# A change to a kernel

A Trainium2 kernel in Tile. Each change is traced through the code before it is run; then its result is given, and at the end why.

## The inputs

From the reference program:

~~~python
kernel_name = 'mk_prb_d2_jaxref_r4_4eaf77'
~~~

The reference program's inputs, by name, type and shape:

~~~text
L0_attn_x: float32 [8, 512, 256]
L0_attn_W_qkv: float32 [256, 768]
L0_attn_b_qkv: float32 [768]
L0_ffn_centroids: float32 [8, 256]
L0_ffn_ln_g: float32 [8, 256]
L0_ffn_ln_b: float32 [8, 256]
L0_ffn_w1: float32 [8, 1024, 256]
L0_ffn_b1: float32 [8, 1024]
L0_ffn_w2: float32 [8, 256, 1024]
L0_ffn_b2: float32 [8, 256]
L1_attn_Wqkv_w: float32 [768, 256]
L1_attn_Wqkv_b: float32 [768]
L1_attn_conv_w: float32 [256, 256, 3]
L1_attn_conv_b: float32 [256]
L1_attn_out_w: float32 [256, 256]
L1_attn_out_b: float32 [256]
L1_ffn_U1: float32 [256, 64]
L1_ffn_V1: float32 [64, 1024]
L1_ffn_b1: float32 [1024]
L1_ffn_U2: float32 [1024, 64]
L1_ffn_V2: float32 [64, 256]
L1_ffn_b2: float32 [256]
~~~

## The kernel

This version passes the check below. Parts that the changes do not touch are left out, as marked.

~~~python
from contextlib import ExitStack
import concourse.bass as bass
import concourse.tile as tile
from concourse import mybir
from concourse.bass import IndirectOffsetOnAxis
from concourse.masks import make_identity, make_upper_triangular
from concourse._compat import with_exitstack
F32 = mybir.dt.float32
BF16 = mybir.dt.bfloat16
I32 = mybir.dt.int32
AF = mybir.ActivationFunctionType
ALU = mybir.AluOpType
AX = mybir.AxisListType
ET = mybir.EngineType
PSUM = bass.MemoryType.PSUM
DRAM = bass.MemoryType.DRAM
P = 128
NB = 8
S = 512
D = 256
NC = S // P
NT = NB * NC
HG = 4
HD = 16
PH = 32
NE = 8
FF = 1024
NFC = FF // P
EPS = 1e-5
NEG = -1e30
TB = 256
NBLK = NB * S // TB + NE - 1
RANK = 64
STEPS = 8
LEAD = STEPS + 2
N_LATE = 4
MOE_PER_STEP = 2.5
LAG = 5
O_W1 = 0
O_W2 = O_W1 + 2 * FF
O_G = O_W2 + NFC * D
O_B = O_G + 2
O_B1 = O_B + 2
O_B2 = O_B1 + NFC
ROW = O_B2 + D
class At:
    def __init__(self, t):
        self.t = t
class Work:
    def __init__(self):
        self.due = []
        self.n = 0
        self.stream = iter(())
        self.gate = 0
        self.room = 0.0
    def add(self, earliest, deadline, cost, fn):
        self.due.append((deadline, self.n, earliest, cost, fn))
        self.n += 1
        self.due.sort(key=lambda d: d[:2])
    def before(self, t):
        while self.due and self.due[0][0] <= t:
            _, _, _, cost, fn = self.due.pop(0)
            self.room -= cost
            fn()
    def fill(self, t, per_step):
        self.room = min(self.room + per_step, 2 * per_step)
        while self.room > 0:
            ready = [d for d in self.due if d[2] <= t]
            if ready and ready[0][0] <= t + 4:
                d = ready[0]
            else:
                cost = next(self.stream, None) if self.gate <= t else None
                if isinstance(cost, At):
                    self.gate = cost.t
                    continue
                if cost is not None:
                    self.room -= cost
                    continue
                if not ready:
                    return
                d = ready[0]
            self.due.remove(d)
            self.room -= d[3]
            d[4]()
    def drain(self):
        while self.due:
            self.due.pop(0)[4]()
        for _ in self.stream:
            pass
@with_exitstack
def block_kernel(ctx: ExitStack, tc: tile.TileContext, x, a0_wqk, a0_bqk, a0_wv, a0_bv, cent, experts,
                 a1_wqk, a1_bqk, a1_wv, a1_bv, conv_w, conv_b, out_w, out_b, u1, v1, f_b1, u2, v2, f_b2, out):
    nc = tc.nc
    ctx.enter_context(tc.manual_schedule(engines={ET.PE, ET.DVE, ET.Activation, ET.Pool}))
    xr = x.rearrange("b (c p) d -> b p c d", p=P)
    outr = out.rearrange("b (c p) d -> b p c d", p=P)
    const = ctx.enter_context(tc.tile_pool(name="const", bufs=1))
    big = ctx.enter_context(tc.tile_pool(name="big", bufs=NB))
    work = ctx.enter_context(tc.tile_pool(name="work", bufs=2))
    small = ctx.enter_context(tc.tile_pool(name="small", bufs=4))
    ps_sc = ctx.enter_context(tc.tile_pool(name="ps_sc", bufs=1, space=PSUM))
    ps_av = ctx.enter_context(tc.tile_pool(name="ps_av", bufs=1, space=PSUM))
    ps_mm = ctx.enter_context(tc.tile_pool(name="ps_mm", bufs=3, space=PSUM))
    dram = ctx.enter_context(tc.tile_pool(name="dram", bufs=1, space=DRAM))
    acc = []
    for b in range(NB):
        a = big.tile([P, NC, D], F32, tag="acc", name=f"acc{b}")
        nc.sync.dma_start(out=a, in_=xr[b])
        acc.append(a)
    ident = const.tile([P, P], F32, name="ident")
    make_identity(nc, ident)
    ident_bf = const.tile([P, P], BF16, name="ident_bf")
    nc.vector.tensor_copy(ident_bf, ident)
    mask_t = const.tile([P, P], BF16, name="mask_t")
    nc.gpsimd.memset(mask_t, 0.0)
    nc.gpsimd.affine_select(
        out=mask_t, in_=mask_t, pattern=[[1, P]], compare_op=ALU.is_ge, fill=NEG, base=0, channel_multiplier=-1
    )
    cmask = const.tile([P, S], F32, name="cmask")
    nc.gpsimd.memset(cmask, 0.0)
    nc.gpsimd.affine_select(
        out=cmask[:, S - P :], in_=cmask[:, S - P :], pattern=[[-1, P]], compare_op=ALU.is_ge, fill=NEG, base=0,
        channel_multiplier=1,
    )
    vbuf = []
    def value_buffer(pool):
        v = pool.tile([P, NC, 16, PH], F32, name=f"v{len(vbuf)}")
        nc.gpsimd.memset(v, 0.0)
        nc.gpsimd.memset(v[:, :, :, HD : HD + 1], 1.0)
        vbuf.append(v)
    for _ in range(2):
        value_buffer(const)
    mbuf = []
    for i in range(2):
        m = const.tile([P, NC, 4, PH], F32, name=f"m{i}")
        nc.gpsimd.memset(m, 0.0)
        mbuf.append(m)
    def mm_tile(name):
        return ps_mm.tile([P, 512], F32, tag="mm", name=name)
    class Norms:
        def __init__(self, pool, bs, nm, twice):
            self.bs, self.nm, self.twice = bs, nm, twice
            n = len(bs) * NC
            self.mv = pool.tile([P, n, 2], F32, name=f"mv{nm}", bufs=1)
            self.rs = pool.tile([P, 2 if twice else 1, n], F32, name=f"rs{nm}", bufs=1)
            self.nm_t = pool.tile([P, n], F32, name=f"nm{nm}", bufs=1)
        def stats(self, i):
            src = acc[self.bs[i]]
            st = small.tile([P, NC, 6], F32, tag="st", name=f"st{self.nm}_{i}")
            for c in range(NC):
                nc.vector.bn_stats(st[:, c, :], src[:, c, :])
                nc.vector.bn_aggr(self.mv[:, i * NC + c, :], st[:, c, :])
        def close(self):
            rs = self.rs
            nc.vector.tensor_scalar(rs[:, 0, :], self.mv[:, :, 1], EPS, None, ALU.add)
            if self.twice:
                nc.vector.tensor_scalar(rs[:, 1, :], self.mv[:, :, 1], 1.0 + EPS, EPS * EPS, ALU.mult, ALU.add)
            nc.scalar.activation(rs, rs, AF.Sqrt)
            nc.vector.reciprocal(rs, rs)
            nc.vector.scalar_tensor_tensor(self.nm_t, self.mv[:, :, 0], -1.0, rs[:, 0, :], ALU.mult, ALU.mult)
        def norm(self, i, dst):
            for c in range(NC):
                n = i * NC + c
                nc.scalar.activation(
                    dst[:, c, :], acc[self.bs[i]][:, c, :], AF.Identity, bias=self.nm_t[:, n : n + 1],
                    scale=self.rs[:, 0, n : n + 1],
                )
    def to_features(src, dst, off, k, nm):
        ps = mm_tile(f"tf{nm}_{k}")
        for c in range(NC):
            nc.tensor.transpose(ps[:, c * P : (c + 1) * P], src[:, c, k * P : (k + 1) * P], ident)
        if k == 0:
            nc.vector.tensor_copy(dst[:, k, off : off + S], ps)
        else:
            nc.scalar.copy(dst[:, k, off : off + S], ps)
    def project(w, col, bias, src, dst, nm, eng):
        ps = mm_tile(f"pj{nm}")
        for k in range(2):
            nc.tensor.matmul(
                ps, lhsT=w[:, k, col : col + P], rhs=src[:, k, :], start=(k == 0), stop=(k == 1)
            )
        if eng == "v":
            nc.vector.tensor_scalar(dst, ps, bias, None, ALU.add)
        else:
            nc.scalar.activation(dst, ps, AF.Identity, bias=bias)
    def values(w, bias, src, dst, h, nm):
        ps = mm_tile(f"vl{nm}_{h}")
        for j in range(2):
            c = 2 * h + j
            for k in range(2):
                nc.tensor.matmul(
                    ps[:, j * D : (j + 1) * D],
                    lhsT=src[:, k, c * P : (c + 1) * P],
                    rhs=w[:, k, :],
                    start=(k == 0),
                    stop=(k == 1),
                )
        for j in range(2):
            nc.vector.tensor_tensor(
                dst[:, 2 * h + j, :, 0:HD],
                ps[:, j * D : (j + 1) * D].rearrange("p (h d) -> p h d", d=HD),
                bias.rearrange("p (h d) -> p h d", d=HD),
                ALU.add,
            )
    n_job = [0]
    class Job:
        def __init__(self, nm, causal, scale, v, g, done):
            self.nm, self.causal, self.scale, self.v, self.g, self.done = nm, causal, scale, v, g, done
            self.q = self.k = None
            self.m = mbuf[n_job[0] % 2]
            n_job[0] += 1
            self.e = {}
            self.av = None
            self.qcs = (0, 3, 2, 1) if causal else (0, 1, 2, 3)
        def scores(self, i):
            qc, pr = self.qcs[i // 2], i % 2
            nk = (qc + 1) * P if self.causal else S
            ps = ps_sc.tile([P, 2, S], F32, tag="mx", name=f"mx{self.nm}_{qc}_{pr}")
            mm = [
                lambda h=h: nc.tensor.matmul(
                    ps[:, h % 2, :nk],
                    lhsT=self.q[h * PH : (h + 1) * PH, qc * P : (qc + 1) * P],
                    rhs=self.k[h * PH : (h + 1) * PH, :nk],
                    start=True,
                    stop=True,
                )
                for h in (2 * pr, 2 * pr + 1)
            ]
            def after():
                if not self.causal:
                    nc.vector.tensor_reduce(
                        self.m[:, qc, 2 * pr : 2 * pr + 2, HD : HD + 1], ps[:, :, :nk], AX.X, ALU.max, negate=True
                    )
                    return
                for h in (2 * pr, 2 * pr + 1):
                    junk = l1.tile([P, S], BF16, tag="junk", name=f"jk{self.nm}_{qc}_{h}")
                    nc.vector.tensor_tensor_reduce(
                        out=junk[:, :nk], in0=ps[:, h % 2, :nk], in1=cmask[:, S - nk :], scale=1.0, scalar=-3e38,
                        op0=ALU.add, op1=ALU.max, accum_out=self.m[:, qc, h, HD : HD + 1],
                    )
            return mm, after
        def shift(self):
            ps = mm_tile(f"mt{self.nm}")
            for qc in range(NC):
                nc.tensor.transpose(
                    ps[:, qc * P : (qc + 1) * P], self.m[:, qc, :, :].rearrange("p h r -> p (h r)"), ident
                )
            nc.vector.tensor_tensor(self.q, self.q, ps, ALU.subtract if self.causal else ALU.add)
        def exps(self, i):
            kc, pr = i // 2, 1 - i % 2
            lo = kc * P if self.causal else 0
            ps = ps_sc.tile([P, 2, S], F32, tag="sc", name=f"sc{self.nm}_{kc}_{pr}")
            mm = [
                lambda h=h: nc.tensor.matmul(
                    ps[:, h % 2, lo:],
                    lhsT=self.k[h * PH : (h + 1) * PH, kc * P : (kc + 1) * P],
                    rhs=self.q[h * PH : (h + 1) * PH, lo:],
                    start=True,
                    stop=not self.causal,
                )
                for h in (2 * pr, 2 * pr + 1)
            ]
            def after():
                if self.causal:
                    for h in range(2):
                        nc.tensor.matmul(
                            ps[:, h, lo : lo + P], lhsT=ident_bf, rhs=mask_t, start=False, stop=True
                        )
                e = work.tile([P, 2, S], F32, tag="e", name=f"e{self.nm}_{kc}_{pr}", bufs=4)
                nc.scalar.activation(e[:, :, lo:], ps[:, :, lo:], AF.Exp, scale=self.scale)
                self.e[kc, pr] = e
            return mm, after
        def attend(self, kc):
            if kc == 0:
                self.av = ps_av.tile([P, S], F32, tag="av", name=f"av{self.nm}")
# ... lines 276 to 285 left out
    def run(jobs, work_of, per_step):
        total = STEPS * len(jobs) + LEAD + 2
        for t in range(total):
            work_of.t = t
            work_of.before(t)
            j, i = divmod(t, STEPS)
            mm, after = [], []
            if j < len(jobs):
                m, a = jobs[j].scores(i)
                mm += m
                after.append(a)
            j2, i2 = divmod(t - LEAD, STEPS)
            if 0 <= j2 < len(jobs):
                m, a = jobs[j2].exps(i2)
                mm += m
                after.append(a)
            for f in mm:
                f()
            for f in after:
                f()
            if i == 0 and 0 < j <= len(jobs):
                jobs[j - 1].shift()
            work_of.fill(t, per_step(t))
            j3, i3 = divmod(t - LEAD - 2, STEPS)
            if 0 <= j3 < len(jobs) and i3 % 2 == 0:
                jobs[j3].attend(i3 // 2)
                if i3 // 2 == NC - 1:
                    jobs[j3].done(jobs[j3], t)
        work_of.drain()
    def second_norm(bs, nm, pause):
        norms = Norms(mid, bs, nm, False)
        fgs = {}
        def gather(b):
            fgs[b] = mid.tile([P, NC, D], F32, tag="fg", name=f"fg{b}", bufs=2)
            for c in range(NC):
                t = b * NC + c
                nc.gpsimd.indirect_dma_start(
                    out=fgs[b][:, c, :],
                    out_offset=None,
                    in_=fs_d[:, :],
                    in_offset=IndirectOffsetOnAxis(ap=pos_i[:, t : t + 1], axis=0),
                )
# ... lines 328 to 339 left out
        for i in range(len(bs) + 1):
            if i < len(bs):
                b = bs[i]
                yns[b] = work.tile([P, NC, D], F32, tag="o", name=f"yn{b}")
                norms.norm(i, yns[b])
                nc.gpsimd.tensor_tensor(acc[b], acc[b], ob_sb.unsqueeze(1).to_broadcast([P, NC, D]), ALU.add)
            if i > 0:
                b = bs[i - 1]
                t = big.tile([P, 2, S], F32, tag="xT", name=f"yT{b}")
# ... lines 349 to 352 left out
    xT = []
    pos_i = const.tile([P, NT], I32, name="pos_i")
    alpha = const.tile([P, NT], F32, name="alpha")
    wrow_i = const.tile([P, NBLK], I32, name="wrow_i")
    hs_d = dram.tile([NBLK * TB, D], F32, name="hs_d")
    fs_d = dram.tile([NBLK * TB, D], F32, name="fs_d")
    xT1 = []
    mids = ExitStack()
    mid = mids.enter_context(tc.tile_pool(name="mid", bufs=1, side="right"))
    u1_sb = mid.tile([P, 2, 2, RANK], F32, name="u1_sb")
    v1_sb = mid.tile([P, FF], F32, name="v1_sb")
    v2_sb = mid.tile([P, D], F32, name="v2_sb")
    fb1_sb = mid.tile([P, NFC], F32, name="fb1_sb")
    u2_sb = mid.tile([P, NFC, RANK], F32, name="u2_sb")
    ob_sb = mid.tile([P, D], F32, name="ob_sb")
    def load_ffn():
        for i in range(2):
            r = slice(i * RANK, (i + 1) * RANK)
            nc.sync.dma_start(out=u1_sb[:, :, i, :], in_=u1)
            nc.sync.dma_start(out=v1_sb[r, :], in_=v1)
            nc.sync.dma_start(out=v2_sb[r, :], in_=v2)
        nc.sync.dma_start(out=fb1_sb, in_=f_b1)
        nc.sync.dma_start(out=u2_sb, in_=u2)
    with ExitStack() as l0:
        w0 = l0.enter_context(tc.tile_pool(name="w0", bufs=1))
        q0 = l0.enter_context(tc.tile_pool(name="q0", bufs=3))
        wqk0 = w0.tile([P, 2, 2 * HG * P], F32, name="wqk0")
        nc.scalar.dma_start(out=wqk0, in_=a0_wqk)
        bqk0 = w0.tile([P, 2 * HG], F32, name="bqk0")
        nc.scalar.dma_start(out=bqk0, in_=a0_bqk)
        wv0 = w0.tile([P, 2, D], F32, name="wv0")
        nc.scalar.dma_start(out=wv0, in_=a0_wv)
        bv0 = w0.tile([P, D], F32, name="bv0")
        nc.scalar.dma_start(out=bv0, in_=a0_bv)
        cent_sb = w0.tile([P, 2, NE], F32, name="cent_sb")
        nc.scalar.dma_start(out=cent_sb, in_=cent)
        later = ExitStack()
        pre = later.enter_context(tc.tile_pool(name="pre", bufs=1))
        aff = pre.tile([P, NT, NE], F32, name="aff")
        zeros = pre.tile([P, 2 * D], F32, name="zeros")
        nc.gpsimd.memset(zeros, 0.0)
        hs_z = hs_d.rearrange("(n p r) d -> n p (r d)", p=P, r=2)
        h0 = []
        def first_norm(norms, i):
            b = norms.bs[i]
            xn = work.tile([P, NC, D], F32, tag="o", name=f"xn{b}")
            norms.norm(i, xn)
            h = pre.tile([P, NC, D], F32, tag="h0", name=f"h0_{b}", bufs=NB)
# ... lines 401 to 409 left out
        def first_features(b, xn):
            t = big.tile([P, 2, S], F32, tag="xT", name=f"xT{b}")
            for k in range(2):
                to_features(xn, t, 0, k, f"a{b}")
            xT.append(t)
# ... lines 415 to 428 left out
        def pt(shape, name, tag=None, bufs=1):
            return pre.tile(shape, F32, name=name, tag=tag or name, bufs=bufs)
# ... lines 431 to 530 left out
        class Block:
            def __init__(self, moe, n):
                self.moe, self.n = moe, n
                self.w = moe.tile([P, ROW], F32, tag="w", name=f"w{n}")
                nc.gpsimd.indirect_dma_start(
                    out=self.w[:, :],
                    out_offset=None,
                    in_=experts,
                    in_offset=IndirectOffsetOnAxis(ap=wrow_i[:, n : n + 1], axis=0),
                )
                self.hs = moe.tile([P, TB // P, D], F32, tag="hs", name=f"hs{n}", bufs=1)
                nc.sync.dma_start(
                    out=self.hs, in_=hs_d[n * TB : (n + 1) * TB, :].rearrange("(j p) d -> p j d", p=P)
                )
            def features(self):
# ... lines 546 to 552 left out
                self.hsT = self.moe.tile([P, 2, TB], F32, tag="hsT", name=f"hsT{n}", bufs=1)
# ... lines 554 to 562 left out
            def hidden(self, f2):
                n, w = self.n, self.w
                if f2 == 0:
                    self.hT = self.moe.tile([P, NFC, TB], F32, tag="hT", name=f"hT{n}", bufs=1)
# ... lines 567 to 586 left out
            def output(self, q):
# ... lines 588 to 601 left out
                f = self.moe.tile([P, TB // P, D], F32, tag="f", name=f"f{n}", bufs=1)
# ... lines 603 to 611 left out
        def stream():
# ... lines 613 to 632 left out
            moe = later.enter_context(tc.tile_pool(name="moe", bufs=2, reuse_waits="tile"))
            load_ffn()
            nc.sync.dma_start(out=ob_sb, in_=out_b)
            fb2_sb = work.tile([P, D], F32, tag="og", name="fb2_sb")
# ... lines 637 to 656 left out
        todo = Work()
        def l0_done(job, t):
            tr = work.tile([P, 16, PH], F32, tag="av_sb", name=f"avt{job.nm}")
            nc.vector.transpose(tr, job.av.rearrange("p (a s) -> p s a", s=16))
            rec = small.tile([P, 16, 1], F32, tag="rec", name=f"rec{job.nm}")
            nc.vector.reciprocal(rec, tr[:, :, HD : HD + 1])
            o = work.tile([P, D], F32, tag="og", name=f"og{job.nm}")
            nc.vector.tensor_tensor(
                o.rearrange("p (s d) -> p s d", d=HD), tr[:, :, 0:HD], rec.to_broadcast([P, 16, HD]), ALU.mult
            )
            a = acc[job.b][:, job.g, :]
            nc.gpsimd.tensor_tensor(a, a, o, ALU.add)
        jobs = []
        for b in range(NB):
            for g in range(HG):
                job = Job(f"0_{b}_{g}", False, 1.0, vbuf[b % 2], g, l0_done)
                job.b = b
                jobs.append(job)
        def l0_project(job, which):
            nm = job.nm
            if which == 0:
                job.q = q0.tile([P, S], F32, tag="qT", name=f"q{nm}")
                project(wqk0, job.g * P, bqk0[:, job.g : job.g + 1], xT[job.b], job.q, f"q{nm}", "v")
            else:
                c = HG + job.g
                job.k = q0.tile([P, S], F32, tag="kT", name=f"k{nm}")
                project(wqk0, c * P, bqk0[:, c : c + 1], xT[job.b], job.k, f"k{nm}", "s")
        for i, job in enumerate(jobs):
            t0 = STEPS * i
            for which in range(2):
                todo.add(t0 - 6, t0 - 2 + which, 1.75, lambda job=job, which=which: l0_project(job, which))
            if job.g == 0:
                for h in range(2):
                    todo.add(
                        t0, t0 + LEAD + h, 1.75,
                        lambda job=job, h=h: values(wv0, bv0, xT[job.b], job.v, h, f"0_{job.b}"),
                    )
        norms = Norms(pre, (0,), "a", True)
        norms.stats(0)
        norms.close()
        first_features(0, first_norm(norms, 0))
        todo.stream = stream()
        run(jobs, todo, lambda t: MOE_PER_STEP)
        later.close()
    w1p = ctx.enter_context(tc.tile_pool(name="w1p", bufs=1, reuse_waits="tile"))
    def load(shape, src, name):
        t = w1p.tile(shape, F32, name=name)
        nc.sync.dma_start(out=t, in_=src)
        return t
    bqk1 = load([P, 2 * HG], a1_bqk, "bqk1")
    wqk1 = load([P, 2, 2 * HG * P], a1_wqk, "wqk1")
    wv1 = load([P, 2, D], a1_wv, "wv1")
    bv1 = load([P, D], a1_bv, "bv1")
    cw_sb = load([P, 2, 3, HG * P], conv_w, "cw_sb")
    cb_sb = load([P, HG], conv_b, "cb_sb")
    ow_sb = load([P, 2, D], out_w, "ow_sb")
    with tc.tile_pool(name="ffn", bufs=1, side="right", reuse_waits="tile") as ffn:
        def ffn_in(b):
            ps = mm_tile(f"fp{b}")
            for k in range(2):
                nc.tensor.matmul(
                    ps, lhsT=u1_sb[:, k, :, :].rearrange("p i r -> p (i r)"), rhs=xT1[b][:, k, :],
                    start=(k == 0), stop=(k == 1),
                )
            pT = ffn.tile([P, S], F32, tag="pT", name=f"pT{b}", bufs=2)
            nc.vector.tensor_copy(pT, ps)
            return pT
        def ffn_hidden(b, c2, pT):
            ps = ps_sc.tile([P, 2, S], F32, tag=("mx", "sc")[c2 % 2], name=f"fh{b}_{c2}")
# ... lines 726 to 730 left out
            hT = ffn.tile([P, 2, S], F32, tag="hT", name=f"gT{b}_{c2}", bufs=3)
# ... lines 732 to 737 left out
        def ffn_rank(pq, c2, hT):
            for i in range(2):
                nc.tensor.matmul(
                    pq[i * RANK : (i + 1) * RANK, :], lhsT=u2_sb[:, 2 * c2 + i, :], rhs=hT[:, i, :],
                    start=(c2 == 0), stop=(c2 == NFC // 2 - 1),
                )
        def ffn_out(b, pq):
            qT = ffn.tile([P, S], F32, tag="qT", name=f"fqT{b}", bufs=2)
            nc.vector.tensor_copy(qT, pq)
            for h in range(2):
                ps = mm_tile(f"fy{b}_{h}")
                for j in range(2):
                    c = 2 * h + j
                    nc.tensor.matmul(
                        ps[:, j * D : (j + 1) * D], lhsT=qT[:, c * P : (c + 1) * P], rhs=v2_sb, start=True, stop=True
                    )
                a = acc[b][:, 2 * h : 2 * h + 2, :].rearrange("p c d -> p (c d)")
                nc.vector.tensor_tensor(a, a, ps, ALU.add)
# ... lines 756 to 760 left out
        pq = None
        out_of = None
        for n, (b, c2) in enumerate(pairs):
            next(late, None)
            if c2 == 1 and b + 1 < NB:
                pTs[b + 1] = ffn_in(b + 1)
            if n + 1 < len(pairs):
                nb, nc2 = pairs[n + 1]
                ahead.append((nb, nc2, ffn_hidden(nb, nc2, pTs[nb])))
            _, _, hT = ahead.pop(0)
            if c2 == 0:
                pq = ps_av.tile([P, S], F32, tag="av", name=f"fq{b}")
            ffn_rank(pq, c2, hT)
            if c2 == NFC // 2 - 1:
                ffn_out(b, pq)
    mids.close()
    l1 = ctx.enter_context(tc.tile_pool(name="l1", bufs=2, reuse_waits="tile"))
    q1 = ctx.enter_context(tc.tile_pool(name="q1", bufs=3, reuse_waits="tile"))
    ctxT = []
    for i in range(2):
        t = l1.tile([P, 2, S + 2], F32, tag=f"ctxT{i}", name=f"ctxT{i}", bufs=1)
        nc.gpsimd.memset(t[:, :, 0:1], 0.0)
        nc.gpsimd.memset(t[:, :, S + 1 : S + 2], 0.0)
        ctxT.append(t)
    value_buffer(l1)
    o1 = {}
    todo1 = Work()
    def l1_project(job, which):
        b, g, nm = job.b, job.g, job.nm
        if which == 0:
            job.q = q1.tile([P, S], F32, tag="qT", name=f"q{nm}")
            project(wqk1, g * P, bqk1[:, g : g + 1], xT1[b], job.q, f"q{nm}", "v")
        else:
            job.k = q1.tile([P, S], F32, tag="kT", name=f"k{nm}", bufs=LAG + 4)
            project(wqk1, (HG + g) * P, bqk1[:, HG + g : HG + g + 1], xT1[b], job.k, f"k{nm}", "s")
    def convolve(job, k):
        b, g, nm = job.b, job.g, job.nm
        if k == 0:
            job.ps = mm_tile(f"cv{nm}")
        for tap in range(3):
            nc.tensor.matmul(
                job.ps,
                lhsT=cw_sb[:, k, tap, g * P : (g + 1) * P],
                rhs=ctxT[b % 2][:, k, tap : tap + S],
                start=(k == 0 and tap == 0),
                stop=(k == 1 and tap == 2),
            )
        if k == 1:
            job.q = q1.tile([P, S], F32, tag="qT", name=f"q{nm}")
            nc.vector.tensor_scalar(job.q, job.ps, cb_sb[:, g : g + 1], None, ALU.add)
            job.k = job.first.k
    def to_tokens(job, av_sb):
        ps = mm_tile(f"ot{job.nm}")
        for qc in range(NC):
            nc.tensor.transpose(ps[:, qc * P : (qc + 1) * P], av_sb[:, qc * P : (qc + 1) * P], ident)
        pv = ps.rearrange("p (c h r) -> p c h r", h=4, r=PH)
        rec = small.tile([P, NC, 4, 1], F32, tag="rec", name=f"rec{job.nm}")
        nc.vector.reciprocal(rec, pv[:, :, :, HD : HD + 1])
        nc.vector.tensor_tensor(
            job.o[:, :, 64 * job.g : 64 * job.g + 64].rearrange("p c (h d) -> p c h d", d=HD),
            pv[:, :, :, 0:HD],
            rec.to_broadcast([P, NC, 4, HD]),
            ALU.mult,
        )
    def l1_done(job, t):
        if job.g == 0:
            o1[job.key, job.b] = work.tile([P, NC, D], F32, tag="o", name=f"o{job.nm}")
        job.o = o1[job.key, job.b]
        av_sb = work.tile([P, S], F32, tag="av_sb", name=f"avs{job.nm}")
# ... lines 830 to 838 left out
        cT = l1.tile([P, 2, S], F32, tag="cT", name=f"cT{b}", bufs=1)
        res = l1.tile([P, NC, D], F32, tag="res", name=f"res{b}", bufs=1)
        for k in range(2):
            todo1.add(t + 2, t + 3, 0.5, lambda k=k: to_features(o, cT, 0, k, f"e{b}"))
        def project_out(h):
            ps = mm_tile(f"op{b}_{h}")
            for j in range(2):
                c = 2 * h + j
                for k in range(2):
                    nc.tensor.matmul(
                        ps[:, j * D : (j + 1) * D],
                        lhsT=cT[:, k, c * P : (c + 1) * P],
                        rhs=ow_sb[:, k, :],
                        start=(k == 0),
                        stop=(k == 1),
                    )
            nc.vector.tensor_tensor(
                res[:, 2 * h : 2 * h + 2, :].rearrange("p c d -> p (c d)"),
                acc[b][:, 2 * h : 2 * h + 2, :].rearrange("p c d -> p (c d)"),
                ps,
                ALU.add,
            )
            if h == 1:
                nc.sync.dma_start(out=outr[b], in_=res)
        for h in range(2):
            todo1.add(t + 4, t + 8 + h, 1.75, lambda h=h: project_out(h))
    firsts, jobs = [], []
    def l1_job(key, n):
        b, g = divmod(n, HG)
        job = Job(f"{key}_{b}_{g}", True, 0.25, vbuf[b % 3], g, l1_done)
        job.b, job.key = b, key
        t0 = STEPS * len(jobs)
        jobs.append(job)
        if key == 1:
            firsts.append(job)
            for which in range(2):
                todo1.add(t0 - 6, t0 - 2 + which, 1.75, lambda which=which: l1_project(job, which))
            if g == 0:
                for h in range(2):
                    todo1.add(
                        t0, t0 + LEAD + h, 1.75, lambda h=h: values(wv1, bv1, xT1[b], job.v, h, f"1_{b}")
                    )
        else:
            job.first = firsts[n]
            ready = STEPS * jobs.index(firsts[b * HG + HG - 1]) + LEAD + STEPS + 3
            for k in range(2):
                todo1.add(max(t0 - 6, ready), t0 - 3 + k, 2.6, lambda k=k: convolve(job, k))
    for n in range(NB * HG + LAG):
        if n < NB * HG:
            l1_job(1, n)
        if n >= LAG:
            l1_job(2, n - LAG)
    run(jobs, todo1, lambda t: 0.9)
def _heads(a, np):
    out = np.zeros((*a.shape[:-1], 16, PH), a.dtype)
    out[..., :HD] = a.reshape(*a.shape[:-1], 16, HD)
    return out.reshape(*a.shape[:-1], 16 * PH)
def _rows(a):
    return a.reshape(2, P, -1).transpose(1, 0, 2)
def _layout(i, np):
    def qkv(w, b):
        kb = _heads(b[D : 2 * D], np).reshape(16, PH)
        kb[:, HD] = 1
        wqk = np.concatenate([_heads(w[:, :D], np), _heads(w[:, D : 2 * D], np)], axis=1)
        bqk = np.concatenate([_heads(b[:D], np).reshape(HG, P), kb.reshape(HG, P)], axis=0)
        return _rows(wqk), bqk.T, _rows(w[:, 2 * D :]), wide(b[2 * D :])
    def wide(a):
        return np.broadcast_to(a[None, :], (P, a.shape[0]))
    g = {k: np.asarray(v) for k, v in i.items()}
    a0 = qkv(g["L0_attn_W_qkv"], g["L0_attn_b_qkv"])
    a1 = qkv(g["L1_attn_Wqkv_w"].T, g["L1_attn_Wqkv_b"])
    def per_part(a):
        return a.reshape(NE, -1, P).transpose(0, 2, 1)
    experts = np.concatenate(
        [
            g["L0_ffn_w1"].reshape(NE, FF, 2, P).transpose(0, 3, 2, 1).reshape(NE, P, 2 * FF),
            g["L0_ffn_w2"].reshape(NE, D, NFC, P).transpose(0, 3, 2, 1).reshape(NE, P, NFC * D),
            per_part(g["L0_ffn_ln_g"]),
            per_part(g["L0_ffn_ln_b"]),
            per_part(g["L0_ffn_b1"]),
            np.broadcast_to(g["L0_ffn_b2"][:, None, :], (NE, P, D)),
        ],
        axis=2,
    ).reshape(NE * P, ROW)
    conv = _heads(g["L1_attn_conv_w"].transpose(1, 2, 0), np)
    conv = conv.reshape(2, P, 3, HG * P).transpose(1, 0, 2, 3)
    return {
        "x": g["L0_attn_x"],
        "a0_wqk": a0[0], "a0_bqk": a0[1], "a0_wv": a0[2], "a0_bv": a0[3],
        "cent": _rows(g["L0_ffn_centroids"].T),
        "experts": experts,
        "a1_wqk": a1[0], "a1_bqk": a1[1], "a1_wv": a1[2], "a1_bv": a1[3],
        "conv_w": conv,
        "conv_b": _heads(g["L1_attn_conv_b"], np).reshape(HG, P).T,
        "out_w": _rows(g["L1_attn_out_w"].T),
        "out_b": wide(g["L1_attn_out_b"]),
        "u1": _rows(g["L1_ffn_U1"]),
        "v1": g["L1_ffn_V1"],
        "f_b1": g["L1_ffn_b1"].reshape(NFC, P).T,
        "u2": g["L1_ffn_U2"].reshape(NFC, P, RANK).transpose(1, 0, 2),
        "v2": g["L1_ffn_V2"],
        "f_b2": wide(g["L1_ffn_b2"]),
    }
def kernel(**inputs):
    import numpy as np
    import concourse.bacc as bacc
    from concourse.bass_utils import run_bass_kernel_spmd as run
    nc = bacc.Bacc("TRN2", target_bir_lowering=False, num_devices=1)
    arrays, args = {}, []
    for name, a in _layout(inputs, np).items():
        a = np.ascontiguousarray(a)
        arrays[f"in_{name}"] = a
        args.append(nc.dram_tensor(f"in_{name}", a.shape, mybir.dt.from_np(a.dtype), kind="ExternalInput").ap())
    args.append(nc.dram_tensor("out_0", (NB, S, D), F32, kind="ExternalOutput").ap())
# ... lines 953 to 957 left out
~~~

## The check

Each version is built for the chip and then run in the instruction-level simulator with its race detector on. The run must end, and the outputs must be finite and agree with the reference within bounds. A version can fail by a data race, a semaphore race, a deadlock, NaN or inf, wrong values, a read of memory that it has not written, or a refusal by the build. The simulator fills memory that was never written with NaN and refuses most reads of bytes that still belong to an earlier tile. Tile gives a tile its slot at its first write; tiles of one tag take their slots in the order in which the code first writes them, while other ready work may be reordered; a deadlock over slots is found when the kernel is built.

## Change 1, to the kernel above

~~~diff
--- before.py
+++ after.py
@@ -32,10 +32,10 @@
 NBLK = NB * S // TB + NE - 1
 RANK = 64
 STEPS = 8
-LEAD = STEPS + 2
+LEAD = STEPS + 4
 N_LATE = 4
 MOE_PER_STEP = 2.5
-LAG = 5
+LAG = 6
 O_W1 = 0
 O_W2 = O_W1 + 2 * FF
 O_G = O_W2 + NFC * D
@@ -91,7 +91,7 @@
 def block_kernel(ctx: ExitStack, tc: tile.TileContext, x, a0_wqk, a0_bqk, a0_wv, a0_bv, cent, experts,
                  a1_wqk, a1_bqk, a1_wv, a1_bv, conv_w, conv_b, out_w, out_b, u1, v1, f_b1, u2, v2, f_b2, out):
     nc = tc.nc
-    ctx.enter_context(tc.manual_schedule(engines={ET.PE, ET.DVE, ET.Activation, ET.Pool}))
+    ctx.enter_context(tc.manual_schedule(engines={ET.PE, ET.DVE, ET.Activation, ET.Pool, ET.SP}))
     xr = x.rearrange("b (c p) d -> b p c d", p=P)
     outr = out.rearrange("b (c p) d -> b p c d", p=P)
     const = ctx.enter_context(tc.tile_pool(name="const", bufs=1))
@@ -116,25 +116,14 @@
     nc.gpsimd.affine_select(
         out=mask_t, in_=mask_t, pattern=[[1, P]], compare_op=ALU.is_ge, fill=NEG, base=0, channel_multiplier=-1
     )
-    cmask = const.tile([P, S], F32, name="cmask")
-    nc.gpsimd.memset(cmask, 0.0)
-    nc.gpsimd.affine_select(
-        out=cmask[:, S - P :], in_=cmask[:, S - P :], pattern=[[-1, P]], compare_op=ALU.is_ge, fill=NEG, base=0,
-        channel_multiplier=1,
-    )
     vbuf = []
     def value_buffer(pool):
-        v = pool.tile([P, NC, 16, PH], F32, name=f"v{len(vbuf)}")
+        v = pool.tile([P, NC, 16, PH], F32, name=f"v{len(vbuf)}", bufs=1)
         nc.gpsimd.memset(v, 0.0)
         nc.gpsimd.memset(v[:, :, :, HD : HD + 1], 1.0)
         vbuf.append(v)
     for _ in range(2):
         value_buffer(const)
-    mbuf = []
-    for i in range(2):
-        m = const.tile([P, NC, 4, PH], F32, name=f"m{i}")
-        nc.gpsimd.memset(m, 0.0)
-        mbuf.append(m)
     def mm_tile(name):
         return ps_mm.tile([P, 512], F32, tag="mm", name=name)
     class Norms:
@@ -173,16 +162,29 @@
             nc.vector.tensor_copy(dst[:, k, off : off + S], ps)
         else:
             nc.scalar.copy(dst[:, k, off : off + S], ps)
-    def project(w, col, bias, src, dst, nm, eng):
+    def key_buffers(pool, n, sign, nm):
+        ks = []
+        for i in range(n):
+            k = pool.tile([P, S], F32, name=f"{nm}{i}", bufs=1)
+            nc.vector.memset(k, sign)
+            ks.append(k)
+        return ks
+    def spread(src, dst, half):
+        for h in range(4):
+            r = half * 64 + h * HD
+            nc.sync.dma_start(out=dst[h * PH : h * PH + HD, :], in_=src[r : r + HD, :])
+    def project(w, col, bias, src, pool, nm, eng, nst=1):
         ps = mm_tile(f"pj{nm}")
         for k in range(2):
             nc.tensor.matmul(
                 ps, lhsT=w[:, k, col : col + P], rhs=src[:, k, :], start=(k == 0), stop=(k == 1)
             )
+        st = pool.tile([P, S], F32, tag=f"st{eng}", name=f"st{nm}", bufs=nst)
         if eng == "v":
-            nc.vector.tensor_scalar(dst, ps, bias, None, ALU.add)
+            nc.vector.tensor_scalar(st, ps, bias, None, ALU.add)
         else:
-            nc.scalar.activation(dst, ps, AF.Identity, bias=bias)
+            nc.scalar.activation(st, ps, AF.Identity, bias=bias)
+        return st
     def values(w, bias, src, dst, h, nm):
         ps = mm_tile(f"vl{nm}_{h}")
         for j in range(2):
@@ -202,25 +204,25 @@
                 bias.rearrange("p (h d) -> p h d", d=HD),
                 ALU.add,
             )
-    n_job = [0]
     class Job:
         def __init__(self, nm, causal, scale, v, g, done):
             self.nm, self.causal, self.scale, self.v, self.g, self.done = nm, causal, scale, v, g, done
             self.q = self.k = None
-            self.m = mbuf[n_job[0] % 2]
-            n_job[0] += 1
+            self.m = None
             self.e = {}
             self.av = None
-            self.qcs = (0, 3, 2, 1) if causal else (0, 1, 2, 3)
+            self.qcs = (1, 0, 3, 2) if causal else (0, 1, 2, 3)
         def scores(self, i):
             qc, pr = self.qcs[i // 2], i % 2
             nk = (qc + 1) * P if self.causal else S
+            if i == 0:
+                self.m = small.tile([P, NC, 4, 1], F32, tag="m", name=f"m{self.nm}")
             ps = ps_sc.tile([P, 2, S], F32, tag="mx", name=f"mx{self.nm}_{qc}_{pr}")
             mm = [
                 lambda h=h: nc.tensor.matmul(
                     ps[:, h % 2, :nk],
-                    lhsT=self.q[h * PH : (h + 1) * PH, qc * P : (qc + 1) * P],
-                    rhs=self.k[h * PH : (h + 1) * PH, :nk],
+                    lhsT=self.q[h * PH : h * PH + HD, qc * P : (qc + 1) * P],
+                    rhs=self.k[h * PH : h * PH + HD, :nk],
                     start=True,
                     stop=True,
                 )
@@ -229,23 +231,23 @@
             def after():
                 if not self.causal:
                     nc.vector.tensor_reduce(
-                        self.m[:, qc, 2 * pr : 2 * pr + 2, HD : HD + 1], ps[:, :, :nk], AX.X, ALU.max, negate=True
+                        self.m[:, qc, 2 * pr : 2 * pr + 2, :], ps[:, :, :nk], AX.X, ALU.max, negate=True
                     )
                     return
                 for h in (2 * pr, 2 * pr + 1):
                     junk = l1.tile([P, S], BF16, tag="junk", name=f"jk{self.nm}_{qc}_{h}")
                     nc.vector.tensor_tensor_reduce(
                         out=junk[:, :nk], in0=ps[:, h % 2, :nk], in1=cmask[:, S - nk :], scale=1.0, scalar=-3e38,
-                        op0=ALU.add, op1=ALU.max, accum_out=self.m[:, qc, h, HD : HD + 1],
+                        op0=ALU.add, op1=ALU.max, accum_out=self.m[:, qc, h, :],
                     )
             return mm, after
         def shift(self):
             ps = mm_tile(f"mt{self.nm}")
-            for qc in range(NC):
-                nc.tensor.transpose(
-                    ps[:, qc * P : (qc + 1) * P], self.m[:, qc, :, :].rearrange("p h r -> p (h r)"), ident
-                )
-            nc.vector.tensor_tensor(self.q, self.q, ps, ALU.subtract if self.causal else ALU.add)
+            nc.tensor.transpose(ps[0 : 4 * NC, 0:P], self.m.rearrange("p c h o -> p (c h o)"), ident)
+            mT = small.tile([4 * NC, P], F32, tag="mT", name=f"mT{self.nm}")
+            nc.vector.tensor_copy(mT, ps[0 : 4 * NC, 0:P])
+            for c in range(NC):
+                nc.sync.dma_start(out=self.q[HD:P:PH, c * P : (c + 1) * P], in_=mT[4 * c : 4 * c + 4, :])
         def exps(self, i):
             kc, pr = i // 2, 1 - i % 2
             lo = kc * P if self.causal else 0
@@ -253,8 +255,8 @@
             mm = [
                 lambda h=h: nc.tensor.matmul(
                     ps[:, h % 2, lo:],
-                    lhsT=self.k[h * PH : (h + 1) * PH, kc * P : (kc + 1) * P],
-                    rhs=self.q[h * PH : (h + 1) * PH, lo:],
+                    lhsT=self.k[h * PH : h * PH + HD + 1, kc * P : (kc + 1) * P],
+                    rhs=self.q[h * PH : h * PH + HD + 1, lo:],
                     start=True,
                     stop=not self.causal,
                 )
@@ -303,7 +305,7 @@
                 f()
             for f in after:
                 f()
-            if i == 0 and 0 < j <= len(jobs):
+            if i == 1 and 0 < j <= len(jobs):
                 jobs[j - 1].shift()
             work_of.fill(t, per_step(t))
             j3, i3 = divmod(t - LEAD - 2, STEPS)
@@ -375,10 +377,11 @@
         nc.sync.dma_start(out=u2_sb, in_=u2)
     with ExitStack() as l0:
         w0 = l0.enter_context(tc.tile_pool(name="w0", bufs=1))
-        q0 = l0.enter_context(tc.tile_pool(name="q0", bufs=3))
-        wqk0 = w0.tile([P, 2, 2 * HG * P], F32, name="wqk0")
+        q0 = l0.enter_context(tc.tile_pool(name="q0", bufs=4))
+        wqk0 = w0.tile([P, 2, 2 * D], F32, name="wqk0")
         nc.scalar.dma_start(out=wqk0, in_=a0_wqk)
-        bqk0 = w0.tile([P, 2 * HG], F32, name="bqk0")
+        bqk0 = w0.tile([P, 4], F32, name="bqk0")
+        kbuf0 = key_buffers(w0, 4, 1.0, "k0_")
         nc.scalar.dma_start(out=bqk0, in_=a0_bqk)
         wv0 = w0.tile([P, 2, D], F32, name="wv0")
         nc.scalar.dma_start(out=wv0, in_=a0_wv)
@@ -672,19 +675,26 @@
                 job = Job(f"0_{b}_{g}", False, 1.0, vbuf[b % 2], g, l0_done)
                 job.b = b
                 jobs.append(job)
-        def l0_project(job, which):
-            nm = job.nm
-            if which == 0:
-                job.q = q0.tile([P, S], F32, tag="qT", name=f"q{nm}")
-                project(wqk0, job.g * P, bqk0[:, job.g : job.g + 1], xT[job.b], job.q, f"q{nm}", "v")
-            else:
-                c = HG + job.g
-                job.k = q0.tile([P, S], F32, tag="kT", name=f"k{nm}")
-                project(wqk0, c * P, bqk0[:, c : c + 1], xT[job.b], job.k, f"k{nm}", "s")
+        def l0_project(i, which):
+            b, g = divmod(i, HG)
+            c = 2 * which + g // 2
+            nm = f"{'qk'[which]}0_{i}"
+            st = project(wqk0, c * P, bqk0[:, c : c + 1], xT[b], q0, nm, "vs"[which])
+            def place(n):
+                job = jobs[i + n]
+                if which == 0:
+                    job.q = q0.tile([P, S], F32, tag="qT", name=f"q{job.nm}")
+                else:
+                    job.k = kbuf0[(i + n) % 4]
+                spread(st, (job.q, job.k)[which], n)
+            place(0)
+            t = STEPS * (i + 1) - 6
+            todo.add(t, t, 0.0, lambda: place(1))
         for i, job in enumerate(jobs):
             t0 = STEPS * i
-            for which in range(2):
-                todo.add(t0 - 6, t0 - 2 + which, 1.75, lambda job=job, which=which: l0_project(job, which))
+            if i % 2 == 0:
+                for which in range(2):
+                    todo.add(t0 - 7, t0 - 4 + which, 1.75, lambda i=i, which=which: l0_project(i, which))
             if job.g == 0:
                 for h in range(2):
                     todo.add(
@@ -703,12 +713,12 @@
         t = w1p.tile(shape, F32, name=name)
         nc.sync.dma_start(out=t, in_=src)
         return t
-    bqk1 = load([P, 2 * HG], a1_bqk, "bqk1")
-    wqk1 = load([P, 2, 2 * HG * P], a1_wqk, "wqk1")
+    bqk1 = load([P, 4], a1_bqk, "bqk1")
+    wqk1 = load([P, 2, 2 * D], a1_wqk, "wqk1")
     wv1 = load([P, 2, D], a1_wv, "wv1")
     bv1 = load([P, D], a1_bv, "bv1")
-    cw_sb = load([P, 2, 3, HG * P], conv_w, "cw_sb")
-    cb_sb = load([P, HG], conv_b, "cb_sb")
+    cw_sb = load([P, 2, 3, D], conv_w, "cw_sb")
+    cb_sb = load([P, 2], conv_b, "cb_sb")
     ow_sb = load([P, 2, D], out_w, "ow_sb")
     with tc.tile_pool(name="ffn", bufs=1, side="right", reuse_waits="tile") as ffn:
         def ffn_in(b):
@@ -775,40 +785,64 @@
                 ffn_out(b, pq)
     mids.close()
     l1 = ctx.enter_context(tc.tile_pool(name="l1", bufs=2, reuse_waits="tile"))
-    q1 = ctx.enter_context(tc.tile_pool(name="q1", bufs=3, reuse_waits="tile"))
+    q1 = ctx.enter_context(tc.tile_pool(name="q1", bufs=5, reuse_waits="tile"))
     ctxT = []
     for i in range(2):
         t = l1.tile([P, 2, S + 2], F32, tag=f"ctxT{i}", name=f"ctxT{i}", bufs=1)
         nc.gpsimd.memset(t[:, :, 0:1], 0.0)
         nc.gpsimd.memset(t[:, :, S + 1 : S + 2], 0.0)
         ctxT.append(t)
+    cmask = l1.tile([P, S], F32, name="cmask", bufs=1)
+    nc.gpsimd.memset(cmask, 0.0)
+    nc.gpsimd.affine_select(
+        out=cmask[:, S - P :], in_=cmask[:, S - P :], pattern=[[-1, P]], compare_op=ALU.is_ge, fill=NEG, base=0,
+        channel_multiplier=1,
+    )
     value_buffer(l1)
     o1 = {}
     todo1 = Work()
-    def l1_project(job, which):
-        b, g, nm = job.b, job.g, job.nm
-        if which == 0:
-            job.q = q1.tile([P, S], F32, tag="qT", name=f"q{nm}")
-            project(wqk1, g * P, bqk1[:, g : g + 1], xT1[b], job.q, f"q{nm}", "v")
-        else:
-            job.k = q1.tile([P, S], F32, tag="kT", name=f"k{nm}", bufs=LAG + 4)
-            project(wqk1, (HG + g) * P, bqk1[:, HG + g : HG + g + 1], xT1[b], job.k, f"k{nm}", "s")
-    def convolve(job, k):
-        b, g, nm = job.b, job.g, job.nm
+    kbuf1 = key_buffers(l1, LAG + 6, -1.0, "k1_")
+    def l1_project(n, which):
+        b, g = divmod(n, HG)
+        c = 2 * which + g // 2
+        nm = f"{'qk'[which]}1_{n}"
+        st = project(wqk1, c * P, bqk1[:, c : c + 1], xT1[b], q1, nm, "vs"[which], 2)
+        def place(i):
+            job = firsts[n + i]
+            if which == 0:
+                job.q = q1.tile([P, S], F32, tag="qT", name=f"q{job.nm}")
+            else:
+                job.k = kbuf1[(n + i) % len(kbuf1)]
+            spread(st, (job.q, job.k)[which], i)
+        place(0)
+        t = firsts[n + 1].t0 - 6
+        todo1.add(t, t, 0.0, lambda: place(1))
+    cv = {}
+    def convolve(n, k):
+        b, g = divmod(n, HG)
+        c = g // 2
         if k == 0:
-            job.ps = mm_tile(f"cv{nm}")
+            cv[n] = mm_tile(f"cv{n}")
         for tap in range(3):
             nc.tensor.matmul(
-                job.ps,
-                lhsT=cw_sb[:, k, tap, g * P : (g + 1) * P],
+                cv[n],
+                lhsT=cw_sb[:, k, tap, c * P : (c + 1) * P],
                 rhs=ctxT[b % 2][:, k, tap : tap + S],
                 start=(k == 0 and tap == 0),
                 stop=(k == 1 and tap == 2),
             )
-        if k == 1:
-            job.q = q1.tile([P, S], F32, tag="qT", name=f"q{nm}")
-            nc.vector.tensor_scalar(job.q, job.ps, cb_sb[:, g : g + 1], None, ALU.add)
-            job.k = job.first.k
+        if k == 0:
+            return
+        st = q1.tile([P, S], F32, tag="stc", name=f"stc{n}", bufs=2)
+        nc.vector.tensor_scalar(st, cv.pop(n), cb_sb[:, c : c + 1], None, ALU.add)
+        def place(i):
+            job = seconds[n + i]
+            job.q = q1.tile([P, S], F32, tag="qT", name=f"q{job.nm}")
+            job.k = firsts[n + i].k
+            spread(st, job.q, i)
+        place(0)
+        t = seconds[n + 1].t0 - 6
+        todo1.add(t, t, 0.0, lambda: place(1))
     def to_tokens(job, av_sb):
         ps = mm_tile(f"ot{job.nm}")
         for qc in range(NC):
@@ -862,46 +896,40 @@
                 nc.sync.dma_start(out=outr[b], in_=res)
         for h in range(2):
             todo1.add(t + 4, t + 8 + h, 1.75, lambda h=h: project_out(h))
-    firsts, jobs = [], []
+    firsts, seconds, jobs = [], [], []
     def l1_job(key, n):
         b, g = divmod(n, HG)
         job = Job(f"{key}_{b}_{g}", True, 0.25, vbuf[b % 3], g, l1_done)
         job.b, job.key = b, key
-        t0 = STEPS * len(jobs)
+        job.t0 = t0 = STEPS * len(jobs)
         jobs.append(job)
         if key == 1:
             firsts.append(job)
-            for which in range(2):
-                todo1.add(t0 - 6, t0 - 2 + which, 1.75, lambda which=which: l1_project(job, which))
+            if n % 2 == 0:
+                for which in range(2):
+                    todo1.add(t0 - 7, t0 - 4 + which, 1.75, lambda which=which: l1_project(n, which))
             if g == 0:
                 for h in range(2):
                     todo1.add(
                         t0, t0 + LEAD + h, 1.75, lambda h=h: values(wv1, bv1, xT1[b], job.v, h, f"1_{b}")
                     )
         else:
-            job.first = firsts[n]
+            seconds.append(job)
             ready = STEPS * jobs.index(firsts[b * HG + HG - 1]) + LEAD + STEPS + 3
-            for k in range(2):
-                todo1.add(max(t0 - 6, ready), t0 - 3 + k, 2.6, lambda k=k: convolve(job, k))
+            if n % 2 == 0:
+                for k in range(2):
+                    todo1.add(max(t0 - 8, ready), t0 - 5 + k, 2.6, lambda k=k: convolve(n, k))
     for n in range(NB * HG + LAG):
         if n < NB * HG:
             l1_job(1, n)
         if n >= LAG:
             l1_job(2, n - LAG)
     run(jobs, todo1, lambda t: 0.9)
-def _heads(a, np):
-    out = np.zeros((*a.shape[:-1], 16, PH), a.dtype)
-    out[..., :HD] = a.reshape(*a.shape[:-1], 16, HD)
-    return out.reshape(*a.shape[:-1], 16 * PH)
 def _rows(a):
     return a.reshape(2, P, -1).transpose(1, 0, 2)
 def _layout(i, np):
     def qkv(w, b):
-        kb = _heads(b[D : 2 * D], np).reshape(16, PH)
-        kb[:, HD] = 1
-        wqk = np.concatenate([_heads(w[:, :D], np), _heads(w[:, D : 2 * D], np)], axis=1)
-        bqk = np.concatenate([_heads(b[:D], np).reshape(HG, P), kb.reshape(HG, P)], axis=0)
-        return _rows(wqk), bqk.T, _rows(w[:, 2 * D :]), wide(b[2 * D :])
+        return _rows(w[:, : 2 * D]), b[: 2 * D].reshape(4, P).T, _rows(w[:, 2 * D :]), wide(b[2 * D :])
     def wide(a):
         return np.broadcast_to(a[None, :], (P, a.shape[0]))
     g = {k: np.asarray(v) for k, v in i.items()}
@@ -920,8 +948,7 @@
         ],
         axis=2,
     ).reshape(NE * P, ROW)
-    conv = _heads(g["L1_attn_conv_w"].transpose(1, 2, 0), np)
-    conv = conv.reshape(2, P, 3, HG * P).transpose(1, 0, 2, 3)
+    conv = g["L1_attn_conv_w"].transpose(1, 2, 0).reshape(2, P, 3, D).transpose(1, 0, 2, 3)
     return {
         "x": g["L0_attn_x"],
         "a0_wqk": a0[0], "a0_bqk": a0[1], "a0_wv": a0[2], "a0_bv": a0[3],
@@ -929,7 +956,7 @@
         "experts": experts,
         "a1_wqk": a1[0], "a1_bqk": a1[1], "a1_wv": a1[2], "a1_bv": a1[3],
         "conv_w": conv,
-        "conv_b": _heads(g["L1_attn_conv_b"], np).reshape(HG, P).T,
+        "conv_b": g["L1_attn_conv_b"].reshape(2, P).T,
         "out_w": _rows(g["L1_attn_out_w"].T),
         "out_b": wide(g["L1_attn_out_b"]),
         "u1": _rows(g["L1_ffn_U1"]),
~~~

### Trace

1. The hunks in order.
   - `LEAD` goes 10 to 12 and `LAG` 5 to 6.
   - `manual_schedule` gains `ET.SP`.
   - `cmask` leaves `const` for `l1`; `mbuf` (m0, m1) is removed; `value_buffer` gets `bufs=1`.
   - New `key_buffers` and `spread` (SP DMAs, SBUF to SBUF). `project` returns a stage tile, tag `stv` or `sts`.
   - `Job.m` becomes a `small` tile [P,4,4,1]; `qcs` changes; scores use 16 rows, exps 17.
   - `shift` does one transpose, a copy to `mT` and four DMAs into `self.q[HD:P:PH, ...]`; it moves to `i == 1`.
   - Layer 0: `q0` bufs=4, `kbuf0` of 4, packed weights, projection per pair of jobs.
   - Layer 1: `q1` bufs=5, `kbuf1` of 12, paired projection and convolution, packed weights.
   - `_layout` loses the padding.

2. Packing. Group g owns features 64g to 64g+63. With i even, `c = 2 * which + g // 2` picks 128 columns: q in chunks 0 and 1, k in 2 and 3. The host gives `w[:, : 2 * D]` and `b[: 2 * D].reshape(4, P).T`, in the same order. `r = half * 64 + h * HD` then takes head 4g+h into rows 32h to 32h+15. For g=3 (n=1, chunk 1) the source is rows 64 to 127 of chunk 1, features 192 to 255. The convolution weight becomes (in, tap, out), [P,2,3,256], matching `cw_sb[:, k, tap, c * P : (c + 1) * P]`; `conv_b` is [P,2]. The packing is consistent.

3. Are unwritten rows read? Scores read 16 rows per head, all from `spread`. Exps read row 32h+16 too. In k, that row is `nc.vector.memset(k, sign)` and `spread` never touches it. In q it comes only from `shift`: partitions 16, 48, 80 and 112, for all four column chunks. Rows 17 to 31 of q stay unwritten, and no printed operand reaches them.

4. The shift's value. The transpose of [128,16] gives row 4c+h of `mT`; DMA c takes rows 4c to 4c+3 into the four heads' rows, columns of chunk c. Layer 0 stores the negated maximum against k's 1.0; layer 1 stores the positive maximum against -1.0. Both give score minus maximum, as the old add and subtract did. `m` is filled for every qc under (1,0,3,2).

5. Legality. The transpose has K=128, M=16 and 128 columns, in one bank. The matmuls have K=16 or 17 at partitions 0, 32, 64 and 96. The strided destination `HD:P:PH` steps partitions in dim 0. The Trainium skill's DMA page says the DGE takes the partition from dim 0 only, so the target is addressed by the permitted dimension. No compute engine sees that step.

6. Does `shift` precede the first exps? Job j shifts at t=8(j+1)+1=8j+9, and exps start at 8j+12. For the last job, 8·len+1 lies below the total 8·len+14. The four DMA writes come earlier in program order than the reading matmuls, so Tile makes the reader wait on them.

7. Layer 0 timing. Job 0's projections have deadlines -4 and -3, so `before(0)` runs them ahead of scores(0); `place(1)` runs at t=2, job 1 scores at 8. In the middle, i=8 projects at 57 to 61 and places job 9 at 66; its scores start at 72. The last pair, i=30, places job 31 at 242, before 248. The single stage slot is next written at 8i+9 or later, after its last reader at 8i+2.

8. Can slots of `qT` deadlock? In layer 0 job j is placed from 8j-7. Exps of j-4 ended at 8j-13, while j-3 lives until 8j-5. Live tiles are j-3 to j: exactly 4 of 4. In layer 1 a convolved job may be placed at 8j-8; j-4 is again dead, so 4 of 5.

9. Key reuse. `kbuf0` for job i+4 is written at 8i+25 or later, after the last exps at 8i+19. In layer 1 second n, for n up to 25, has index 2n+7, so it reads `kbuf1[n%12]` until 16n+75. First n+12 has index 2n+18 and is projected from 16n+137. No key is overwritten before its last reader in program order.

10. Layer 1 stages. Pair members are at most 16 steps apart, so a stage lasts until about t0+10, while the next pair of its kind starts about 24 steps after t0 and has a second slot; the tight tail has 8-step spacing and `place(1)` at t0+2, with the next convolution from t0+8. The tail in numbers: first 31 has index 56, so done at 468 and ready at 471; second 28 has index 60, t0=480, convolution from 472 with deadlines 475 and 476. The context-write deadlines in `l1_done` are left out; `ready` keeps its old distance from done, since both move with `LEAD`.

11. Values and attention. Batch b's last layer-0 attend is at 32b+44, and `vbuf[b % 2]` is rewritten from 32b+64. In layer 1 the last second attends until 64b+124 and values for b+3 start at 64b+144. An `e` tile's distance from exps to attend is still at most 2 steps.

12. Could SP in program order hang? Each SP wait for data is on an earlier producer, on an earlier reader of what it overwrites or on the release of an earlier tile. The counts of steps 8 to 10 show, for the `qT`, key and layer-1 stage slots, the last reader written before the next claimant, so the added queue order closes no cycle there.

13. Space in layer 1, in bytes, printed tiles: const 17756, big 65536, work 30720, small 2944, w1p 15384, l1 53280, q1 22528: 208148. The same count before the change is 205868. Usable is about 212992, leaving 4844 for unseen tiles.

14. Space in layer 0: wqk0 -4096, bqk0 -16, kbuf0 +8192, q0 0 (8192+2048+2048 against 12288), cmask -2048, m0 and m1 -4096, `m` +256, `mT` +2048: +240. If `pre` is already released when `moe` opens, printed tiles are const, big, work and small 116956, mid 17440 with fg, w0 15440, q0 12288, moe 49248: 211372, slack 1620 before unseen tiles. Parts of `stream`, `features` and `hidden` are left out, so this total cannot be completed; the growth itself is 240 bytes.

15. Names. `cmask` and `l1` are assigned before layer 1's `run`; `firsts` and `seconds` are complete before any deferred `place`. `firsts[n + i].k` is set long before second n+i is placed. `xT[b]` must exist one step earlier than before (32b-7); its supply in `stream` is left out, as are the gates of `second_norm`.

16. Weighing. No printed line shows a fault. The riskiest new access is the exps' read of row 32h+16 of q, closed by `nc.sync.dma_start(out=self.q[HD:P:PH, c * P : (c + 1) * P], in_=mT[4 * c : 4 * c + 4, :])` at 8j+9, ahead of 8j+12. Remaining doubt is the thin SBUF margin (a build refusal) and unseen stream gates. The forecast is a pass.

Verdict before the run: it passes the check (chance of passing: 73 in 100).

### Result

The version passed the check.

## Why change 1 passed

A near version deadlocked:

~~~text
DeadlockException: Deadlock detected!
Tile q0_1_1_744 (needed by I-745, InstDMACopy from kernel.py::173) is waiting for a slot of tag 'qT' of pool 'q0' (bufs=4); all of that tag's slots are held by q0_0_1_221, q0_0_2_358, q0_0_3_360, q0_1_0_742.
If the tiles on a line above must be live at the same time, raise bufs= for their tag or give some of them another tag.
  line 974, in kernel: with tile.TileContext(nc) as tc:
~~~

From that version to this one (the hunks that bear on the fault; 11 others are left out):

~~~diff
--- before.py
+++ after.py
@@ -684,5 +681,5 @@
             nm = f"{'qk'[which]}0_{i}"
             st = project(wqk0, c * P, bqk0[:, c : c + 1], xT[b], q0, nm, "vs"[which])
-            for n in range(2):
+            def place(n):
                 job = jobs[i + n]
                 if which == 0:
@@ -691,4 +688,7 @@
                     job.k = kbuf0[(i + n) % 4]
                 spread(st, (job.q, job.k)[which], n)
+            place(0)
+            t = STEPS * (i + 1) - 6
+            todo.add(t, t, 0.0, lambda: place(1))
         for i, job in enumerate(jobs):
             t0 = STEPS * i
~~~

Layer 0 `qT` had no slot to spare. Job j's q is read by exps at 8j+12 to 8j+19, and `q0` gives that tag four slots. In the passing version `place(0)` for job 4 comes at 25 or later, after job 0's last exps at 19. Job 5 is held by `t = STEPS * (i + 1) - 6` until 34, after job 1's last exps at 27. At most four tiles are live, so each claim follows, in program order, the last reader of the slot it reuses.

The near version ran `for n in range(2):` inside the projection of i=4. Its own step times are not printed; with those of the passing version, that projection is ready at 25 with deadline 28, and the fill at 25 may take it. Job 5's q would then be claimed while job 1 still had exps at 26 and 27. The message matches: `q0_1_1_744` waits, with `q0_0_1_221`, `q0_0_2_358`, `q0_0_3_360` and `q0_1_0_742` holding the slots.

In the passing version SP follows written order; if the near version has the same `manual_schedule` line, which is not printed, I-745 holds back later SP work. Likely a PE instruction ahead of job 1's last exps needed such work; the message does not name that edge. The rule, a claim no earlier than the release of the slot it takes when the holder's last reader needs work queued behind the claim, comes from the code and the message. A build deadlock gives no program.

On a chip. No chip run of this version is shown, and a pass in the simulator leaves that open.

The trace in hindsight. Steps 7 and 8 decided it: `place(1)` at t0-6, and "Exps of j-4 ended at 8j-13, while j-3 lives until 8j-5". Recounted, both hold, and 4 of 4 is right. The byte sums of steps 13 and 14 recount to 208148 and 211372. The pass settles the two doubts left open: unseen tiles do fit the space, and the `stream` gates do supply `xT[b]` in time. Steps 10, 13, 14 and 15 rested partly on left-out lines, and step 12 leaned on steps 8 to 10 rather than on a full walk of the SP order.

To carry over. When one projection feeds several jobs and an engine is put into written order, compare each tile's first-write step with the last read of the tile whose slot it takes. Delaying the claim, rather than the shared computation, can be what keeps the slot count sufficient.
